# Decoder block: state-space mixer, attention, gated experts, and a six-node cell

A Trainium2 kernel in raw Bass, and a series of changes to it. Each change is traced through the code, then its result is given.

Each of 16 trips through a `Fori` loop processes four batch entries, the slots, whose work items `schedule()` merges into one list, `SCHEDULE`. PE, ACT, DVE and Pool each walk that list in order and do their own part of the items that involve them. Matmul results other than those in `acc` pass through six PSUM banks: `TURN` gives each job a bank and a turn number, `claim` makes PE wait until the bank's previous job has been read, and `bank_full` and `bank_read` count fills and reads. The `dt` job is special, because ACT reads its bank once at `dt` and again at the separate item `z`, where the bank is handed back. At the end of a trip every compute engine drains, the sync engine stores `y`, clears the trip's semaphores and releases the engines through `go`.

## The inputs

The reference program's inputs, by name, type and shape:

~~~text
x: float32 [64, 128, 128]
ctx_1024: float32 [64, 120, 128]
mask_BxS2_bf1: bool [64, 120]
L0_attn_in_proj_w: float32 [4640, 128]
L0_attn_z_bias: float32 [256]
L0_attn_conv_w: float32 [4352, 4]
L0_attn_conv_b: float32 [4352]
L0_attn_D: float32 [32]
L0_attn_out_proj_w: float32 [128, 256]
L0_xattn_Wq: float32 [128, 128]
L0_xattn_bq: float32 [128]
L0_xattn_Wk: float32 [128, 128]
L0_xattn_bk: float32 [128]
L0_xattn_Wv: float32 [128, 128]
L0_xattn_bv: float32 [128]
L0_xattn_Wo: float32 [128, 128]
L0_xattn_bo: float32 [128]
L0_ffn_Wg: float32 [8, 128]
L0_ffn_W1: float32 [8, 256, 128]
L0_ffn_b1: float32 [8, 256]
L0_ffn_W2: float32 [8, 256, 128]
L0_ffn_b2: float32 [8, 256]
L0_ffn_W3: float32 [8, 128, 256]
L0_ffn_b3: float32 [8, 128]
L1_attn_Wq: float32 [128, 128]
L1_attn_Wk: float32 [128, 128]
L1_attn_Wv: float32 [128, 128]
L1_xattn_qkv_w: float32 [384, 128]
L1_xattn_qkv_b: float32 [384]
L1_xattn_sa_out_w: float32 [128, 128]
L1_xattn_sa_out_b: float32 [128]
L1_xattn_in_proj_w: float32 [384, 128]
L1_xattn_in_proj_b: float32 [384]
L1_xattn_mha_out_w: float32 [128, 128]
L1_xattn_mha_out_b: float32 [128]
L1_xattn_lin1_w: float32 [512, 128]
L1_xattn_lin1_b: float32 [512]
L1_xattn_lin2_w: float32 [128, 512]
L1_xattn_lin2_b: float32 [128]
L1_xattn_ln1_g: float32 [128]
L1_xattn_ln1_b: float32 [128]
L1_xattn_ln2_g: float32 [128]
L1_xattn_ln2_b: float32 [128]
L1_xattn_ln3_g: float32 [128]
L1_xattn_ln3_b: float32 [128]
L1_ffn_ew: float32 [6, 3]
L1_ffn_act_w: float32 [6]
L1_ffn_We: float32 [20, 128, 128]
L1_ffn_be: float32 [20, 128]
L1_ffn_Wq: float32 [6, 128, 128]
L1_ffn_Wk: float32 [6, 128, 128]
L1_ffn_Wv: float32 [6, 128, 128]
L1_ffn_Wo: float32 [6, 128, 128]
L1_ffn_ln_g: float32 [128]
L1_ffn_ln_b: float32 [128]
~~~

## The kernel

This version passes the check below. Parts that the changes do not touch are left out, as marked.

~~~python
from contextlib import ExitStack
import numpy as np
import concourse.bass as bass
from concourse import mybir
F32 = mybir.dt.float32
BF16 = mybir.dt.bfloat16
U8 = mybir.dt.uint8
U32 = mybir.dt.uint32
ALU = mybir.AluOpType
ACT = mybir.ActivationFunctionType
AX = mybir.AxisListType.X
P = 128
BATCH, TOK, CTX, DM = 64, 128, 120, 128
SLOTS = 4
TRIPS = BATCH // SLOTS
M_HEADS, M_STATE, M_INNER, TAPS = 32, 64, 256, 4
M_XBC = M_INNER + 2 * M_HEADS * M_STATE
M_BC_TILES = (M_XBC - M_INNER) // P
M_C0 = M_BC_TILES // 2
M_PD = M_INNER // M_HEADS
M_STEPS = M_HEADS // 8
CONV_JOBS = 1 + M_BC_TILES // 4
EXPERTS, DFF = 8, 256
FT = DFF // P
NODES, MAX_PREV, EDGES = 6, 5, 20
FF_TILES = 4
NEG_BIG = -1.0e30
RING = 6
def cell_plan():
    plan, lind = [], 0
    for c in range(NODES):
        n = min(c + 1, MAX_PREV)
        src = c - n
        plan.append(dict(eq=lind + n - 1, ek=lind, ev=lind + n // 2, q=c, k=src + 1, v=src + n // 2 + 1))
        lind += n
    return plan
CELL = cell_plan()
class Attention:
    def __init__(self, n, heads, keys, causal=False, cell=None):
        self.n, self.heads, self.keys, self.causal, self.cell = n, heads, keys, causal, cell
        self.dh = DM // heads
        self.quads = heads // 4
        self.scale = float(1.0 / np.sqrt(np.float32(self.dh)))
CROSS0 = Attention(0, 16, CTX)
SELF1 = Attention(1, 16, TOK, causal=True)
CROSS1 = Attention(2, 8, CTX)
CELLS = [Attention(3 + c, 8, TOK, cell=c) for c in range(NODES)]
ATTENTIONS = [CROSS0, SELF1, CROSS1] + CELLS
MISC = {}
MISC_COLS = 0
for _name, _n in (("out", 256), ("q0", 128), ("k0", 128), ("v0", 128), ("o0", 128), ("gate", 8),
                  ("q1", 128), ("k1", 128), ("v1", 128), ("sav", 128), ("sao", 128), ("q2", 128),
                  ("k2", 128), ("v2", 128), ("o2", 128), ("lin1", 512), ("lin2", 512)):
    MISC[_name] = (MISC_COLS, _n)
    MISC_COLS += _n
ROWS = {}
ROW_COLS = 0
for _name, _n in (("z_bias", 256), ("bv0", 128), ("bo0", 128), ("sab", 128),
                  ("bv2", 128), ("bo2", 128), ("lin2b", 128), ("g1", 128), ("b1", 128), ("g2", 128),
                  ("b2", 128), ("g3", 128), ("b3", 128), ("gc", 128), ("bc", 128), ("ew", 18),
                  ("act", 6), ("D", 32)):
    ROWS[_name] = (ROW_COLS, _n)
    ROW_COLS += _n
COLS = {}
COL_COLS = 0
for _name, _n in (("conv_b", M_XBC // P), ("taps", TAPS * (M_XBC // P)), ("bq0", 1), ("bk0", 1), ("sav", 1), ("bq2", 1), ("bk2", 1),
                  ("lin1", 4), ("be", EDGES), ("e1", EXPERTS * FT), ("e2", EXPERTS * FT)):
    COLS[_name] = (COL_COLS, _n)
    COL_COLS += _n
SHAPE = {}
SHAPE_COLS = 0
for _name, _n in (("ident", 128), ("tri", 128), ("onehot", 32), ("iota", 8), ("heads16", 16), ("heads8", 8), ("fill", 1)):
    SHAPE[_name] = (SHAPE_COLS, _n)
    SHAPE_COLS += _n
def chain():
    def attention(a):
        if a.cell is not None:
            yield ("edges", a, 1)
        yield ("qkv", a, 1)
        yield ("scores", a, 1)
        yield ("turn_p", a, 1)
        yield ("pv", a, 1)
        if a is not SELF1:
            yield ("turn_o", a, 1)
            yield ("project", a, 1)
    def normed(name):
        yield ("norm", name, 1)
        yield ("turn_x", name, 1)
    yield ("dt", None, 1)
    yield ("z", None, 1)
    yield ("conv", 1, 9)
    yield ("conv", 2, 9)
    yield ("conv_silu", 1, 3)
    yield ("conv", 0, 3)
    yield ("cum", None, 6)
    yield ("conv_silu", 2, 4)
    yield ("conv", 3, 9)
    yield ("conv_silu", 0, 4)
    for c in range(4, CONV_JOBS):
        yield ("conv", c, 9)
        yield ("conv_silu", c - 1, 3)
    yield ("conv_silu", CONV_JOBS - 1, 2)
    yield ("turn_xs", None, 5)
    yield ("ssd", 0, 2)
    for t in range(1, M_STEPS):
        yield ("ssd", t, 9)
        yield ("ssd_out", t - 1, 3 if t > 1 else 2)
    yield ("ssd_out", M_STEPS - 1, 2)
    yield ("gated", None, 1)
    yield ("turn_y", None, 1)
    yield ("mixer_out", None, 1)
    yield from normed("x1")
    yield from attention(CROSS0)
    yield from normed("x2")
    yield ("gate", None, 1)
    for c in range(EXPERTS * FT // 4):
        yield ("experts_up", c, 1)
    yield ("turn_comb", None, 1)
    yield ("experts_down", None, 1)
    yield from normed("x3")
    yield from attention(SELF1)
    yield from normed("x4")
    yield ("own_values", None, 1)
    yield ("own_out", None, 1)
    yield from normed("xa")
    yield from attention(CROSS1)
    yield from normed("xb")
    yield ("lin1", None, 1)
    yield ("lin2", None, 1)
    yield ("norm", "xc", 1)
    yield ("add_x4", None, 1)
    yield from normed("x5")
    for a in CELLS:
        yield from attention(a)
    yield ("turn_node", None, 1)
    yield ("norm", "node", 1)
    yield ("add_x5", None, 1)
    yield ("norm", "x6", 1)
def engine_times(kind, what):
    if kind in ("scores", "turn_p", "pv"):
        q = what.quads
        if kind == "scores":
            return ("pool", 0.6 * q), ("pe", 0.95 * q), ("dve", 1.3 * q), ("act", 0.65 * q)
        if kind == "turn_p":
            return ("pe", 0.3 * q), (("dve", 1.3 * q) if what.causal else ("act", 0.6 * q))
        return ("pe", 0.15 * q), ("dve", 0.5)
    if kind == "qkv":
        return ("pe", 0.75), ("dve" if what in (CROSS0, CROSS1) else "act", 0.9)
    if kind == "project":
        return (("pe", 0.25), ("dve", 0.3)) if what.cell is not None else (("pe", 0.25), ("dve", 0.9), ("pool", 0.5))
    if kind == "norm":
        return (("dve", 0.25),) + ((("pool", 0.7),) if what in ("xa", "xb", "xc", "node") else ())
    return {
        "dt": (("pe", 1.8), ("act", 0.7), ("dve", 0.2)),
        "z": (("act", 0.8), ("pool", 0.7)),
        "conv": (("pe", 0.5 if what == 0 else 0.95), ("act", 0.6 if what == 0 else 1.1),
                 ("dve", 1.7 if what == 0 else 3.3)),
        "conv_silu": (("act", 0.7), ("pool", 1.3)),
        "cum": (("pe", 0.25), ("dve", 1.5)),
        "turn_xs": (("pe", 0.3), ("act", 0.4)),
        "ssd": (("pe", 5.0), ("act", 0.5), ("dve", 1.3)),
        "ssd_out": (("pe", 0.3),),
        "gated": (("dve", 1.0),),
        "turn_y": (("pe", 0.3), ("act", 0.4)),
        "mixer_out": (("pe", 0.9), ("dve", 0.7), ("pool", 0.5)),
        "turn_x": (("pe", 0.1), ("act", 0.3)),
        "edges": (("pe", 0.7), ("act", 0.8)),
        "turn_o": (("pe", 0.1), ("act", 0.3)),
        "gate": (("pe", 0.05), ("dve", 1.0)),
        "experts_up": (("pe", 1.9), ("act", 1.8), ("pool", 1.3), ("dve", 1.1)),
        "turn_comb": (("pe", 0.1), ("act", 0.3)),
        "experts_down": (("pe", 3.9), ("dve", 3.6), ("pool", 0.5)),
        "own_values": (("pe", 0.25), ("act", 0.3)),
        "own_out": (("pe", 0.25), ("dve", 0.8), ("pool", 0.5)),
        "lin1": (("pe", 0.95), ("act", 1.1)),
        "lin2": (("pe", 0.95), ("dve", 0.8), ("pool", 0.5)),
        "add_x4": (("dve", 0.6), ("pool", 0.5)),
        "turn_node": (("pe", 0.1), ("dve", 0.6), ("pool", 0.5)),
        "add_x5": (("dve", 0.6), ("pool", 0.5)),
    }[kind]
def psum_jobs(kind, what, s):
    if kind == "conv":
        yield (kind, s, what)
    elif kind == "ssd":
        for name in ("decay", "bc"):
            for odd in range(2):
                yield (name, what, s, odd)
    elif kind in ("dt", "cum", "turn_xs", "turn_y", "mixer_out", "gate", "turn_comb", "own_values", "own_out", "lin1", "lin2",
                "turn_node"):
        yield (kind, s)
    elif kind == "turn_x":
        yield (kind, what, s)
    elif kind in ("edges", "qkv", "turn_o", "project"):
        yield (kind, what.n, s)
    elif kind in ("scores", "turn_p"):
        for j in range(what.quads):
            yield (kind, what.n, s, j)
    elif kind == "experts_up":
        yield ("up_g", s, what)
        yield ("up_v", s, what)
    elif kind == "experts_down":
        yield ("down_b", s)
        yield ("down", s, 0)
        yield ("down", s, 1)
HOP = 0.15
NEAR = 0.5
def schedule():
    items = list(chain())
    left = [sum(t for i in items[k:] for _, t in engine_times(*i[:2])) for k in range(len(items) + 1)]
    free = dict(pe=0.0, act=0.0, dve=0.0, pool=0.0)
    ends = [[] for _ in range(SLOTS)]
    released = [0.0] * RING
    unread = {}
    turns = 0
    def start(s):
        kind, what, lag = items[len(ends[s])]
        banks = len(list(psum_jobs(kind, what, s)))
        at = ends[s][-lag] if len(ends[s]) >= lag else 0.0
        if banks:
            at = max(at, released[len(released) - RING])
        return max(at, free[engine_times(kind, what)[0][0]])
    while any(len(e) < len(items) for e in ends):
        late = [s for s in unread if len(released) - unread[s] >= RING - 1]
        choices = []
        for s in late or range(SLOTS):
            k = len(ends[s])
            if k < len(items) and (items[k][:2] != ("ssd", 0) or turns == s):
                choices.append((start(s), -left[k], s))
        soonest = min(choices)[0]
        _, _, s = min((c for c in choices if c[0] <= soonest + NEAR), key=lambda c: c[1:])
        kind, what, _ = items[len(ends[s])]
        at = start(s)
        for engine, t in engine_times(kind, what):
            at = free[engine] = max(at, free[engine]) + t
            at += HOP
        if kind == "dt":
            unread[s] = len(released)
        if kind == "z":
            del unread[s]
        released += [at] * len(list(psum_jobs(kind, what, s)))
        ends[s].append(at)
        turns += kind == "gated"
        yield kind, what, s
SCHEDULE = list(schedule())
def order_of(*kinds):
    return {item: i for i, item in enumerate(x for x in SCHEDULE if x[0] in kinds)}
SCORES, PV, CONV, SSD = order_of("scores"), order_of("pv"), order_of("conv"), order_of("ssd")
SILU = order_of("conv_silu", "experts_up")
JOBS = [job for item in SCHEDULE for job in psum_jobs(*item)]
TURN = {job: (i % RING, i // RING + 1) for i, job in enumerate(JOBS)}
def build_decoder(nc, d, out):
    slots = range(SLOTS)
    ctx = ExitStack()
    with ctx:
        def sb(name, shape, dt=F32):
            return ctx.enter_context(nc.sbuf_tensor(name, shape, dt))
        def sem(name):
            return ctx.enter_context(nc.semaphore(name))
        in_w = sb("in_w", [P, M_XBC + M_INNER + M_HEADS])
        up_w = sb("up_w", [P, 2, EXPERTS * DFF])
        down_w = sb("down_w", [P, FT, EXPERTS, DM])
        edge_w = sb("edge_w", [P, EDGES, DM])
        cell_qk_w = sb("cell_qk_w", [P, 2, NODES, P])
        cell_vo_w = sb("cell_vo_w", [P, 2, NODES, DM])
        misc_w = sb("misc_w", [P, MISC_COLS])
        rows = sb("rows", [P, ROW_COLS])
        cols = sb("cols", [P, COL_COLS])
        shape_c = sb("shape_c", [P, SHAPE_COLS])
        expert_b3 = sb("expert_b3", [EXPERTS, DM])
        ident_h = sb("ident_h", [P, P], BF16)
        causal_h = sb("causal_h", [P, P], BF16)
        onehot_h = sb("onehot_h", [P, M_HEADS], BF16)
        neg_onehot_h = sb("neg_onehot_h", [P, M_HEADS], BF16)
        edge_bias = sb("edge_bias", [P, 3 * NODES])
        big = sb("big", [P, SLOTS, 32, P])
        ring_l = sb("ring_l", [P, 4, 512])
        x_in_T = sb("x_in_T", [P, SLOTS, TOK])
        head_values = sb("head_values", [P, SLOTS, 280])
        tanh_v = sb("tanh_v", [P, 2, 512])
        top_score = sb("top_score", [P, SLOTS, 16])
        sums = sb("sums", [P, SLOTS, 16])
        ctx_T = sb("ctx_T", [P, SLOTS, CTX])
# ... lines 283 to 299 left out
        inv = sb("inv", [P, SLOTS, 16])
        gate = sb("gate", [P, SLOTS, 8])
        top = sb("top", [P, SLOTS, 8])
        top_i = sb("top_i", [P, SLOTS, 8], U32)
# ... lines 304 to 306 left out
        def w(name):
            o, n = MISC[name]
            return misc_w[:, o:o + n]
        def row(name):
            o, n = ROWS[name]
            return rows[:, o:o + n]
        def col(name, i=0):
            o, n = COLS[name]
            return cols[:, o + i:o + i + 1]
        def colset(name):
            o, n = COLS[name]
            return cols[:, o:o + n]
        def const(name):
            o, n = SHAPE[name]
            return shape_c[:, o:o + n]
        ident = const("ident")
        ones_row = const("tri")[0:1, :]
        def tile(s, i, n=1):
            return big[:, s, i, :] if n == 1 else big[:, s, i:i + n, :]
        def x_T(s):
            return tile(s, 0)
        def attn_T(s, a):
            return tile(s, 1) if a.cell is None else tile(s, 15)
        def attn_N(s, a):
            return tile(s, 4) if a.cell is None else tile(s, 14)
        def edge_T(s, i):
            return tile(s, 7 + i)
        def queries_T(s):
            return tile(s, 11)
        def keys_T(s):
            return tile(s, 12)
        def probs(s, j):
            return tile(s, 16 + 4 * j, 4)
        def values(s, a):
            o = 0 if a.heads == 16 else 144
            return head_values[:, s, o:o + a.heads * (a.dh + 1)].rearrange("p (h c) -> p h c", h=a.heads)
# ... lines 343 to 351 left out
        bank = [ctx.enter_context(nc.psum_tensor(f"bank{i}", [P, 512], F32)) for i in range(RING)]
        acc = [ctx.enter_context(nc.psum_tensor(f"acc{i}", [P, 512], F32)) for i in range(2)]
# ... lines 354 to 390 left out
        WEIGHT_LOADS = 16 * 12
        block = ctx.enter_context(nc.Block())
        def arrived(eng, job):
            b, n = TURN[job]
            eng.wait_ge(bank_full[b], n)
            return bank[b]
        def read_out(ins, job):
            ins.then_inc(bank_read[TURN[job][0]], 1)
        def wait_read(eng, job):
            b, n = TURN[job]
            eng.wait_ge(bank_read[b], n)
        def end_trip(eng, name):
            eng.drain().then_inc(engines_done, 1)
            eng.wait_ge(go[name], 1)
            eng.nop().then_inc(go[name], -1)
        def conv_tiles(c):
            return range(2) if c == 0 else range(4 * c - 2, 4 * c + 2)
        def conv_result(s, c):
            if c == 0:
                return xs_N[:, s, :].rearrange("p (t c) -> p t c", t=2)
            return big[:, s, 4 * c - 4:4 * c, :]
        LN = {"x1": 0, "x2": 1, "x3": 2, "x4": 3, "xa": 4, "xb": 5, "xc": 6, "x5": 7, "node": 8, "x6": 9}
        AFFINE = {"xa": ("g1", "b1", 0), "xb": ("g2", "b2", 1), "xc": ("g3", "b3", 2), "node": ("gc", "bc", 3)}
        def exps_before(a):
            return sum(b.quads for b in ATTENTIONS[:a.n])
        @block.sync
        def _(sync):
            def load_x(i):
                sync.dma_start(x_in_T[:], d["x_T"][i]).then_inc(x_loaded, 16)
            def load_ctx(i):
                sync.dma_start(ctx_T[:], d["ctx_T"][i]).then_inc(ctx_loaded, 16)
                sync.dma_start(mask_u8[:], d["mask"][i].partition_broadcast(P)).then_inc(ctx_loaded, 16)
# ... lines 423 to 426 left out
            for dst, name in ((cols, "cols"), (shape_c, "shape"), (misc_w, "misc"), (up_w, "up"),
                              (down_w, "down"), (edge_w, "edge"), (cell_qk_w, "cell_qk"),
                              (cell_vo_w, "cell_vo"), (expert_b3, "b3")):
                sync.dma_start(dst[:], d[name]).then_inc(weights_in, 16)
            load_ctx(0)
            def store_and_clear(i):
                for s in slots:
                    sync.wait_ge(x_norm[s], LN["x6"] + 1)
                sync.dma_start(out[i], y[:]).then_inc(stored, 16)
                sync.wait_ge(stored, 16)
                sync.wait_ge(engines_done, 4)
                sync.sem_clear(trip_sems)
                sync.nop().then_inc(stored, -16)
                sync.nop().then_inc(res_loaded, -16)
            with sync.Fori(0, TRIPS - 1) as i:
                sync.dma_start(x_N[:], d["x"][i]).then_inc(res_loaded, 16)
                for s in slots:
                    wait_read(sync, ("mixer_out", s))
                sync.nop().then_inc(x_loaded, -16)
                load_x(i + 1)
                for s in slots:
                    arrived(sync, ("qkv", CROSS1.n, s))
                sync.nop().then_inc(ctx_loaded, -32)
                load_ctx(i + 1)
                store_and_clear(i)
                for name in go:
                    sync.sem_inc(go[name], 1)
            sync.dma_start(x_N[:], d["x"][TRIPS - 1]).then_inc(res_loaded, 16)
            store_and_clear(TRIPS - 1)
            for name in go:
                sync.sem_inc(go[name], 1)
        @block.tensor
        def _(pe):
            order = iter(JOBS)
            def claim(job):
                assert next(order) == job, job
                b, n = TURN[job]
                if n > 1:
                    pe.wait_ge(bank_read[b], n - 1)
                return bank[b]
            def filled(ins, job):
                ins.then_inc(bank_full[TURN[job][0]], 1)
            def mm(o, lhsT, rhs, start=True, stop=True):
                return pe.matmul(o, lhsT, rhs, start=start, stop=stop, skip_group_check=True)
            pe.wait_ge(weights_in, WEIGHT_LOADS)
            pe.wait_ge(dve_init, 1)
            pe.wait_ge(pool_init, 1)
            with pe.Fori(0, TRIPS):
                pe.wait_ge(x_loaded, 16)
                def projections(s):
                    b = claim(("dt", s))
                    mm(b[:, 0:M_INNER + M_HEADS], x_in_T[:, s, :], in_w[:, M_XBC:], stop=False)
                    filled(mm(b[:, 0:M_INNER], ones_row, row("z_bias")[0:1, :], start=False), ("dt", s))
                def conv_input(s, c):
                    job = ("conv", s, c)
                    b = claim(job)
                    for t, ch in enumerate(conv_tiles(c)):
                        ins = mm(b[:, t * P:(t + 1) * P], in_w[:, ch * P:(ch + 1) * P], x_in_T[:, s, :])
                    filled(ins, job)
                def running_sums(s):
                    b = claim(("cum", s))
                    pe.wait_ge(dt_ready[s], 1)
                    filled(mm(b[0:96, 0:TOK], dt3[:, s].rearrange("p a h -> p (a h)"), const("tri")), ("cum", s))
                def turn_xs(s):
                    b = claim(("turn_xs", s))
                    pe.wait_ge(silu_done, SILU[("conv_silu", 0, s)] + 1)
                    for c in range(2):
                        ins = pe.transpose(b[:, c * P:(c + 1) * P], xs_N[:, s, c * P:(c + 1) * P], ident)
                    filled(ins, ("turn_xs", s))
                def ssd_products(s, t):
                    if t == 0:
                        wait_read(pe, ("cum", s))
                    for odd in range(2):
                        job = ("decay", t, s, odd)
                        b = claim(job)
                        mm(b[:], ident_h[:], causal_h[:, :].unsqueeze(1).to_broadcast([P, 4, P]), stop=False)
                        h0 = 8 * t + odd
                        heads = onehot_h[0:96, h0:h0 + 7:2]
                        mm(b[:], cum3[:, s, :], heads.unsqueeze(2).to_broadcast([96, 4, P]), start=False, stop=False)
                        for m in range(4):
                            h = h0 + 2 * m
                            ins = mm(b[:, m * P:(m + 1) * P], neg_onehot_h[0:96, h:h + 1].to_broadcast([96, P]),
                                     cum3[:, s, :], start=False, stop=(m == 3))
                        filled(ins, job)
                    be = [claim(("bc", t, s, odd)) for odd in range(2)]
                    if t == 0:
                        pe.wait_ge(silu_done, SILU[("conv_silu", CONV_JOBS - 1, s)] + 1)
                    for m in range(4):
                        for odd in range(2):
                            r = slice(64 * odd, 64 * odd + 64)
                            c = 4 * t + m
                            ins = mm(be[odd][:, m * P:(m + 1) * P], big[r, s, c, :], big[r, s, M_C0 + c, :])
                            if m == 3:
                                filled(ins, ("bc", t, s, odd))
                def ssd_outputs(s, t):
                    u = SSD[("ssd", t, s)]
                    if t == 0:
                        wait_read(pe, ("turn_xs", s))
                        if s > 0:
                            pe.wait_ge(gated_ready[s - 1], 1)
                    for odd in range(2):
                        wait_read(pe, ("bc", t, s, odd))
                        for m in range(4):
                            h = 8 * t + 2 * m + odd
                            ins = mm(acc[0][:, h * M_PD:(h + 1) * M_PD],
                                     ring_l[:, 2 * (u % 2) + odd, m * P:(m + 1) * P],
                                     xs_N[:, s, h * M_PD:(h + 1) * M_PD])
                    ins.then_inc(ssd_read, 1)
                for kind, what, s in SCHEDULE:
                    if kind in ("edges", "qkv", "scores", "turn_p", "pv", "turn_o", "project"):
                        a, n = what, what.n
                    if kind == "dt":
                        projections(s)
                    elif kind == "conv":
                        conv_input(s, what)
                    elif kind == "cum":
                        running_sums(s)
                    elif kind == "turn_xs":
                        turn_xs(s)
                    elif kind == "ssd":
                        ssd_products(s, what)
                    elif kind == "ssd_out":
                        ssd_outputs(s, what)
                    elif kind == "turn_y":
                        b = claim((kind, s))
                        pe.wait_ge(gated_ready[s], 1)
# ... lines 553 to 555 left out
                    elif kind == "mixer_out":
                        b = claim((kind, s))
                        wait_read(pe, ("turn_y", s))
                        for c in range(2):
                            ins = mm(b[:, 0:DM], y_T[s][:, c, :], w("out")[:, c * P:(c + 1) * P], start=(c == 0),
# ... lines 561 to 570 left out
                    elif kind == "edges":
                        c = CELL[a.cell]
                        b = claim((kind, n, s))
                        if a.cell == 0:
                            wait_read(pe, ("turn_x", "x5", s))
                        else:
                            wait_read(pe, ("project", n - 1, s))
                        for i, (e, src) in enumerate(((c["eq"], c["q"]), (c["ek"], c["k"]), (c["ev"], c["v"]))):
                            ins = mm(b[:, i * P:(i + 1) * P], edge_w[:, e, :], tile(s, src))
                        filled(ins, (kind, n, s))
                    elif kind == "qkv":
                        b = claim((kind, n, s))
                        if a.cell is not None:
                            src_q, src_k, src_v = (edge_T(s, i) for i in range(3))
                            wait_read(pe, ("edges", n, s))
                            wq, wk, wv = cell_qk_w[:, 0, a.cell, :], cell_qk_w[:, 1, a.cell, :], cell_vo_w[:, 0, a.cell, :]
                        else:
                            src_q = x_T(s)
                            src_k = src_v = x_T(s) if a is SELF1 else ctx_T[:, s, :]
                            wait_read(pe, ("turn_x", {CROSS0: "x1", SELF1: "x3", CROSS1: "xa"}[a], s))
                            if a is CROSS0:
                                pe.wait_ge(ctx_loaded, 32)
# ... lines 593 to 596 left out
                    elif kind == "scores":
                        o = SCORES[(kind, what, s)]
                        wait_read(pe, ("qkv", n, s))
                        for j in range(a.quads):
                            job = (kind, n, s, j)
# ... lines 602 to 619 left out
                    elif kind == "pv":
# ... lines 621 to 625 left out
                        for j in range(a.quads):
                            wait_read(pe, ("turn_p", n, s, j))
                            for m in range(4):
                                h = 4 * j + m
# ... lines 630 to 636 left out
                    elif kind == "project":
                        b = claim((kind, n, s))
                        wait_read(pe, ("turn_o", n, s))
                        if a.cell is None:
                            filled(mm(b[:, 0:DM], attn_T(s, a), w(f"o{n}")), (kind, n, s))
                        else:
                            filled(mm(b[:, 0:TOK], cell_vo_w[:, 1, a.cell, :], attn_T(s, a)), (kind, n, s))
                    elif kind == "gate":
                        b = claim((kind, s))
                        wait_read(pe, ("turn_x", "x2", s))
                        filled(mm(b[:, 0:EXPERTS], x_T(s), w("gate")), (kind, s))
                    elif kind == "experts_up":
# ... lines 649 to 658 left out
                    elif kind == "experts_down":
                        b = claim(("down_b", s))
                        wait_read(pe, ("turn_comb", s))
                        filled(mm(b[:, 0:DM], comb_T[s], expert_b3[:]), ("down_b", s))
                        for half in range(2):
                            b = claim(("down", s, half))
                            for e in range(4 * half, 4 * half + 4):
                                if e % 2 == 0:
                                    wait_read(pe, ("up_v", s, e // 2))
                                for f in range(FT):
                                    ins = mm(b[:, (e % 4) * DM:(e % 4 + 1) * DM], hid[s][:, FT * e + f, :],
                                             down_w[:, f, e, :], start=(f == 0), stop=(f == FT - 1))
                            filled(ins, ("down", s, half))
                    elif kind == "own_values":
                        b = claim((kind, s))
                        wait_read(pe, ("turn_x", "x4", s))
                        filled(mm(b[:, 0:TOK], w("sav"), x_T(s)), (kind, s))
                    elif kind == "own_out":
                        b = claim((kind, s))
                        wait_read(pe, ("own_values", s))
                        filled(mm(b[:, 0:DM], sa_T[s], w("sao")), (kind, s))
                    elif kind == "lin1":
                        b = claim((kind, s))
                        wait_read(pe, ("turn_x", "xb", s))
                        for t in range(FF_TILES):
                            ins = mm(b[:, t * P:(t + 1) * P], w("lin1")[:, t * P:(t + 1) * P], x_T(s))
                        filled(ins, (kind, s))
                    elif kind == "lin2":
                        b = claim((kind, s))
                        wait_read(pe, ("lin1", s))
                        for t in range(FF_TILES):
                            ins = mm(b[:, 0:DM], hid2[s][:, t, :], w("lin2")[:, t * P:(t + 1) * P], start=(t == 0),
                                     stop=(t == FF_TILES - 1))
                        filled(ins, (kind, s))
                    elif kind == "turn_node":
                        b = claim((kind, s))
                        wait_read(pe, ("project", CELLS[-1].n, s))
                        filled(pe.transpose(b[:, 0:P], tile(s, NODES), ident), (kind, s))
                assert next(order, None) is None
                end_trip(pe, "pe")
        @block.scalar
        def _(act):
            with act.Fori(0, TRIPS):
                steps = [0]
                def link(ins):
                    steps[0] += 1
                    ins.then_inc(act_step, 1)
                    act.wait_ge(act_step, steps[0])
                def softplus(s):
                    b = arrived(act, ("dt", s))
                    link(act.activation(sp[:, s, 0, :], b[:, M_INNER:M_INNER + M_HEADS], ACT.Abs))
                    link(act.activation(sp[:, s, 0, :], sp[:, s, 0, :], ACT.Exp, scale=-1.0))
                    act.activation(sp[:, s, 1, :], sp[:, s, 0, :], ACT.Ln, bias=1.0).then_inc(softplus_ready[s], 1)
                def z_halves(s):
                    b = arrived(act, ("dt", s))
                    act.wait_ge(dt_ready[s], 1)
                    act.activation(z_silu[:, s, :], b[:, 0:M_INNER], ACT.Copy, scale=0.5)
                    read_out(act.activation(xs_N[:, s, :], b[:, 0:M_INNER], ACT.Tanh, scale=0.5), ("dt", s))
                def conv_heads(s, c):
                    b = arrived(act, ("conv", s, c))
                    if c == 0:
                        act.wait_ge(z_ready[s], 1)
                    v = conv_result(s, c)
                    for t, ch in enumerate(conv_tiles(c)):
                        ins = act.activation(v[:, t, :], b[:, t * P:(t + 1) * P], ACT.Identity,
                                             scale=col("taps", TAPS * ch + TAPS - 1), bias=col("conv_b", ch))
                    ins.then_inc(conv_head, 1)
                def conv_tanhs(s, c):
                    i = SILU[("conv_silu", c, s)]
                    v = conv_result(s, c)
                    n = v.shape[1]
                    wait_read(act, ("conv", s, c))
                    if i >= 2:
                        act.wait_ge(silu_done, i - 1)
                    act.activation(tanh_v[:, i % 2, 0:n * P].rearrange("p (t c) -> p t c", t=n), v,
                                   ACT.Tanh).then_inc(tanh_done, 1)
                for kind, what, s in SCHEDULE:
# ... lines 736 to 790 left out
                    elif kind == "experts_up":
# ... lines 792 to 797 left out
                        read_out(ins, ("up_g", s, what))
                        wait_read(act, ("up_g", s, what))
                        if i >= 2:
                            act.wait_ge(silu_done, i - 1)
# ... lines 802 to 819 left out
        def _(pool):
# ... lines 821 to 824 left out
            with pool.Fori(0, TRIPS):
                steps = [0]
                def link(ins):
                    steps[0] += 1
                    ins.then_inc(pool_step, 1)
                    pool.wait_ge(pool_step, steps[0])
                pool.wait_ge(ctx_loaded, 32)
                pool.tensor_scalar(key_off[:], mask_u8[0:3], -1.0, None, ALU.add).then_inc(mask_ready, 1)
                NORM_OF = {("mixer_out", None): "x1", ("project", CROSS0): "x2", ("experts_down", None): "x3",
# ... lines 834 to 836 left out
                for kind, what, s in SCHEDULE:
# ... lines 838 to 852 left out
                    elif kind == "scores":
                        a = what
                        o = SCORES[(kind, what, s)]
                        wait_read(pool, ("qkv", a.n, s))
                        if o >= 2:
                            a2, s2 = next(k[1:] for k, v in SCORES.items() if v == o - 2)
# ... lines 859 to 872 left out
                    elif kind == "z":
                        wait_read(pool, ("dt", s))
                        link(pool.tensor_tensor(xs_N[:, s, :], xs_N[:, s, :], z_silu[:, s, :], ALU.mult))
                        pool.tensor_tensor(z_silu[:, s, :], xs_N[:, s, :], z_silu[:, s, :], ALU.add).then_inc(z_ready[s], 1)
                end_trip(pool, "pool")
        @block.vector
        def _(dve):
            inits = [0]
            def settle(ins):
                inits[0] += 1
                ins.then_inc(dve_init_step, 1)
                dve.wait_ge(dve_init_step, inits[0])
# ... lines 885 to 898 left out
            with dve.Fori(0, TRIPS):
                steps = [0]
                def link(ins):
                    steps[0] += 1
                    ins.then_inc(dve_step, 1)
                    dve.wait_ge(dve_step, steps[0])
                def take(ins, job):
                    read_out(ins, job)
                    wait_read(dve, job)
                def y_statistics(s):
                    link(dve.bn_stats(stats[:, s, :], y[:, s, :]))
                    dve.bn_aggr(mv[:, s, :], stats[:, s, :]).then_inc(y_stats[s], 1)
                def normalise(name, s, dst):
                    dve.wait_ge(rstd_ready[s], LN[name] + 1)
                    dve.tensor_scalar(dst, y[:, s, :], mv[:, s, 0:1], rstd[:, s, 1:2], ALU.subtract,
                                      ALU.mult).then_inc(x_norm[s], 1)
                def add_residual(job, s, residual, bias=None):
                    b = arrived(dve, job)
                    take(dve.tensor_tensor(y[:, s, :], b[:, 0:DM], residual, ALU.add), job)
                    if bias is not None:
                        link(dve.tensor_tensor(y[:, s, :], y[:, s, :], row(bias), ALU.add))
                    y_statistics(s)
                def softplus_sum(s):
                    b = arrived(dve, ("dt", s))
                    dve.wait_ge(softplus_ready[s], 1)
                    a_log = b[:, M_INNER:M_INNER + M_HEADS].unsqueeze(1).to_broadcast([P, 3, M_HEADS])
                    ln = sp[:, s, 1, :].unsqueeze(1).to_broadcast([P, 3, M_HEADS])
                    dve.scalar_tensor_tensor(out=dt3[:, s], in0=a_log, scalar=0.0, in1=ln, op0=ALU.max,
                                             op1=ALU.add).then_inc(dt_ready[s], 1)
                def conv_taps(s, c):
                    dve.wait_ge(conv_head, CONV[("conv", c, s)] + 1)
                    b = bank[TURN[("conv", s, c)][0]]
                    v = conv_result(s, c)
                    tiles = conv_tiles(c)
                    first = steps[0]
                    for back in range(1, TAPS):
                        for t, ch in enumerate(tiles):
                            if back > 1:
                                dve.wait_ge(dve_step, first + (back - 2) * len(tiles) + t + 1)
                            ins = dve.scalar_tensor_tensor(out=v[:, t, back:], in0=b[:, t * P:(t + 1) * P - back],
                                                           scalar=col("taps", TAPS * ch + TAPS - 1 - back),
# ... lines 940 to 945 left out
                def split_sums(s):
                    job = ("cum", s)
                    b = arrived(dve, job)
                    link(dve.tensor_copy(cum3[:, s, :], b[0:96, 0:TOK]))
                    link(dve.tensor_tensor(cum_rest[:], b[0:96, 0:TOK], cum3[:, s, :], ALU.subtract))
                    link(dve.tensor_copy(cum_mid[:], cum_rest[:]))
                    link(dve.tensor_copy(cum3[32:64, s, :], cum_rest[32:64, :]))
                    link(dve.tensor_tensor(cum_rest[:], cum_rest[:], cum_mid[:], ALU.subtract))
                    take(dve.tensor_copy(cum3[64:96, s, :], cum_rest[64:96, :]), job)
                def decay_products(s, t):
                    u = SSD[("ssd", t, s)]
                    for odd in range(2):
                        b = arrived(dve, ("bc", t, s, odd))
                        wait_read(dve, ("decay", t, s, odd))
                        m = ring_l[:, 2 * (u % 2) + odd, :]
                        read_out(dve.tensor_tensor(m, b[:], m, ALU.mult), ("bc", t, s, odd))
                def gate_output(s):
                    dve.wait_ge(ssd_read, M_STEPS * (s + 1))
                    dve.wait_ge(z_ready[s], 1)
                    xs = xs_N[:, s, :]
                    xs_h = xs.rearrange("p (h c) -> p h c", h=M_HEADS)
                    link(dve.tensor_tensor(xs_h, xs_h, row("D").unsqueeze(2).to_broadcast([P, M_HEADS, M_PD]),
                                           ALU.mult))
                    link(dve.tensor_tensor(xs, acc[0][:, 0:M_INNER], xs, ALU.add))
                    dve.tensor_tensor(xs, xs, z_silu[:, s, :], ALU.mult).then_inc(gated_ready[s], 1)
                for kind, what, s in SCHEDULE:
# ... lines 972 to 1003 left out
                    elif kind == "scores":
                        first = steps[0]
                        banks = []
                        def less_maximum(j):
                            m = top_score[:, s, 4 * j:4 * j + 4]
                            dve.wait_ge(dve_step, first + j + 1)
                            read_out(dve.tensor_tensor(
                                probs(s, j)[:, :, 0:a.keys], banks[j],
                                m.unsqueeze(2).to_broadcast([P, 4, a.keys]), ALU.subtract), (kind, n, s, j))
                        for j in range(a.quads):
# ... lines 1014 to 1016 left out
                            dve.tensor_reduce(top_score[:, s, 4 * j:4 * j + 4], banks[j], AX,
                                              ALU.max).then_inc(dve_step, 1)
                            if j:
                                less_maximum(j - 1)
# ... lines 1021 to 1117 left out
    def turned(v, n):
        return np.ascontiguousarray(v.reshape(n, P).T)
# ... lines 1120 to 1170 left out
def kernel(**inputs):
    import concourse.bacc as bacc
    from concourse.bass_utils import run_bass_kernel_spmd
    arrays = _host_layout({k: np.asarray(v) for k, v in inputs.items()})
    nc = bacc.Bacc("TRN2", target_bir_lowering=False, num_devices=1)
    d = {k: nc.dram_tensor("in_" + k, v.shape, mybir.dt.from_np(v.dtype), kind="ExternalInput").ap()
         for k, v in arrays.items()}
    out = nc.dram_tensor("out_x", (BATCH, TOK, DM), F32, kind="ExternalOutput").ap()
    build_decoder(nc, d, out.rearrange("(n s) t c -> n t s c", s=SLOTS))
    r = run_bass_kernel_spmd(nc, [{"in_" + k: v for k, v in arrays.items()}], core_ids=[0])
    return r.results[0]["out_x"]
~~~

## The check

Each version is built for the chip and then run in the instruction-level simulator with its race detector on. The run must end, and the outputs must be finite and agree with the reference within bounds. A version can fail by a data race (a PSUM bank conflict among them), a semaphore race, a deadlock, NaN or inf, wrong values, a read of memory that it has not written, or a refusal by the build. The simulator fills memory that was never written with NaN and refuses most reads of bytes that still belong to an earlier tile.

## Change 1, to the kernel above

~~~diff
--- before.py
+++ after.py
@@ -87,8 +87,8 @@
         yield ("norm", name, 1)
         yield ("turn_x", name, 1)
     yield ("dt", None, 1)
-    yield ("z", None, 1)
     yield ("conv", 1, 9)
+    yield ("z", None, 2)
     yield ("conv", 2, 9)
     yield ("conv_silu", 1, 3)
     yield ("conv", 0, 3)
@@ -178,30 +178,6 @@
         "turn_node": (("pe", 0.1), ("dve", 0.6), ("pool", 0.5)),
         "add_x5": (("dve", 0.6), ("pool", 0.5)),
     }[kind]
-def psum_jobs(kind, what, s):
-    if kind == "conv":
-        yield (kind, s, what)
-    elif kind == "ssd":
-        for name in ("decay", "bc"):
-            for odd in range(2):
-                yield (name, what, s, odd)
-    elif kind in ("dt", "cum", "turn_xs", "turn_y", "mixer_out", "gate", "turn_comb", "own_values", "own_out", "lin1", "lin2",
-                "turn_node"):
-        yield (kind, s)
-    elif kind == "turn_x":
-        yield (kind, what, s)
-    elif kind in ("edges", "qkv", "turn_o", "project"):
-        yield (kind, what.n, s)
-    elif kind in ("scores", "turn_p"):
-        for j in range(what.quads):
-            yield (kind, what.n, s, j)
-    elif kind == "experts_up":
-        yield ("up_g", s, what)
-        yield ("up_v", s, what)
-    elif kind == "experts_down":
-        yield ("down_b", s)
-        yield ("down", s, 0)
-        yield ("down", s, 1)
 HOP = 0.15
 NEAR = 0.5
 def schedule():
@@ -209,36 +185,25 @@
     left = [sum(t for i in items[k:] for _, t in engine_times(*i[:2])) for k in range(len(items) + 1)]
     free = dict(pe=0.0, act=0.0, dve=0.0, pool=0.0)
     ends = [[] for _ in range(SLOTS)]
-    released = [0.0] * RING
-    unread = {}
     turns = 0
-    def start(s):
-        kind, what, lag = items[len(ends[s])]
-        banks = len(list(psum_jobs(kind, what, s)))
-        at = ends[s][-lag] if len(ends[s]) >= lag else 0.0
-        if banks:
-            at = max(at, released[len(released) - RING])
-        return max(at, free[engine_times(kind, what)[0][0]])
     while any(len(e) < len(items) for e in ends):
-        late = [s for s in unread if len(released) - unread[s] >= RING - 1]
         choices = []
-        for s in late or range(SLOTS):
-            k = len(ends[s])
-            if k < len(items) and (items[k][:2] != ("ssd", 0) or turns == s):
-                choices.append((start(s), -left[k], s))
+        for s, e in enumerate(ends):
+            k = len(e)
+            if k == len(items) or (items[k][:2] == ("ssd", 0) and turns != s):
+                continue
+            kind, what, lag = items[k]
+            ready = e[k - lag] if k >= lag else 0.0
+            choices.append((max(ready, free[engine_times(kind, what)[0][0]]), -left[k], s))
         soonest = min(choices)[0]
         _, _, s = min((c for c in choices if c[0] <= soonest + NEAR), key=lambda c: c[1:])
-        kind, what, _ = items[len(ends[s])]
-        at = start(s)
+        e = ends[s]
+        kind, what, lag = items[len(e)]
+        at = e[len(e) - lag] if len(e) >= lag else 0.0
         for engine, t in engine_times(kind, what):
             at = free[engine] = max(at, free[engine]) + t
             at += HOP
-        if kind == "dt":
-            unread[s] = len(released)
-        if kind == "z":
-            del unread[s]
-        released += [at] * len(list(psum_jobs(kind, what, s)))
-        ends[s].append(at)
+        e.append(at)
         turns += kind == "gated"
         yield kind, what, s
 SCHEDULE = list(schedule())
@@ -246,7 +211,32 @@
     return {item: i for i, item in enumerate(x for x in SCHEDULE if x[0] in kinds)}
 SCORES, PV, CONV, SSD = order_of("scores"), order_of("pv"), order_of("conv"), order_of("ssd")
 SILU = order_of("conv_silu", "experts_up")
-JOBS = [job for item in SCHEDULE for job in psum_jobs(*item)]
+def psum_jobs():
+    for kind, what, s in SCHEDULE:
+        if kind == "conv":
+            yield (kind, s, what)
+        elif kind == "ssd":
+            for name in ("decay", "bc"):
+                for odd in range(2):
+                    yield (name, what, s, odd)
+        elif kind in ("dt", "cum", "turn_xs", "turn_y", "mixer_out", "gate", "turn_comb", "own_values", "own_out", "lin1", "lin2",
+                    "turn_node"):
+            yield (kind, s)
+        elif kind == "turn_x":
+            yield (kind, what, s)
+        elif kind in ("edges", "qkv", "turn_o", "project"):
+            yield (kind, what.n, s)
+        elif kind in ("scores", "turn_p"):
+            for j in range(what.quads):
+                yield (kind, what.n, s, j)
+        elif kind == "experts_up":
+            yield ("up_g", s, what)
+            yield ("up_v", s, what)
+        elif kind == "experts_down":
+            yield ("down_b", s)
+            yield ("down", s, 0)
+            yield ("down", s, 1)
+JOBS = list(psum_jobs())
 TURN = {job: (i % RING, i // RING + 1) for i, job in enumerate(JOBS)}
 def build_decoder(nc, d, out):
     slots = range(SLOTS)
~~~

The change moves `z` behind `conv` 1 in `chain()`, drops the bank and `late` bookkeeping from `schedule()`, and makes `psum_jobs` walk the finished `SCHEDULE`. Two things are to be checked: whether `z_halves` reads each `("dt", s)` bank before ACT waits on any job that depends on that bank's next `claim`, and whether `conv_heads` for `c == 0` still follows the `z` that raises `z_ready[s]`.

The only printed `read_out` of a `("dt", s)` bank stands in `z_halves`. The four `dt` have the most `left`, so they are jobs 0 to 3 and leave `free["pe"]` at 7.2 and `free["act"]` at 8.05. Lag 9 makes `conv` 1 ready at 0.0. Slot 0's is job 4 (PE 8.15, ACT 9.4). Its `z` would start at 9.4, beyond 8.15 + `NEAR`, so slot 1's `conv` 1 is job 5 (PE 9.1, ACT 10.5), and by the same comparison slot 2's is job 6. `TURN[("conv", 2, 1)]` is (0, 2).

There `claim` makes PE wait for `bank_read[0]` at 1, which `z_halves(0)` raises. On ACT `z_halves(0)` follows `conv_heads(2, 1)`, whose `arrived` waits for `bank_full[0]` at 2. PE raises that only after its claim. ACT does not pass its wait, so PE and ACT wait on each other for good.

Within a slot `z` is item 2 and `conv` 0 item 5, so the order for `z_ready[s]` holds. The first trip stops before it matters.

Verdict: it deadlocks.

Result: the version deadlocked.

~~~text
DeadlockException: Deadlock detected!
simulate(): machine quiescent with 72 timeline(s) still parked — deadlock:
  core 0 I-161: parked on DeviceAcquire { device: Engine { engine: PE, component: WAIT_STAGE }, role: OTHER, parts: DeviceParts { mask: 65535, mode: 0 } }
  core 0 I-161: parked on SemWait { wait: SyncWait { sync_type: semaphore, id: 121, ant_name: Some("bank_read0"), wait_mode: sem_ge_imm, wait_value: Some(1), wait_reg: None }, receive_overhead_ns: 29 }
  core 0 I-162: parked on DeviceAcquire { device: Engine { engine: PE, component: WAIT_STAGE }, role: OTHER, parts: DeviceParts { mask: 65535, mode: 0 } }
  core 0 I-163: parked on DeviceAcquire { device: Engine { engine: PE, component: WAIT_STAGE }, role: OTHER, parts: DeviceParts { mask: 65535, mode: 0 } }
[cut]
~~~

## Change 2, to the kernel above

This one passes the check and is taken as given; some later changes start from it.

~~~diff
--- before.py
+++ after.py
@@ -246,7 +246,32 @@
     return {item: i for i, item in enumerate(x for x in SCHEDULE if x[0] in kinds)}
 SCORES, PV, CONV, SSD = order_of("scores"), order_of("pv"), order_of("conv"), order_of("ssd")
 SILU = order_of("conv_silu", "experts_up")
-JOBS = [job for item in SCHEDULE for job in psum_jobs(*item)]
+def psum_jobs():
+    for kind, what, s in SCHEDULE:
+        if kind == "conv":
+            yield (kind, s, what)
+        elif kind == "ssd":
+            for name in ("decay", "bc"):
+                for odd in range(2):
+                    yield (name, what, s, odd)
+        elif kind in ("dt", "cum", "turn_xs", "turn_y", "mixer_out", "gate", "turn_comb", "own_values", "own_out", "lin1", "lin2",
+                    "turn_node"):
+            yield (kind, s)
+        elif kind == "turn_x":
+            yield (kind, what, s)
+        elif kind in ("edges", "qkv", "turn_o", "project"):
+            yield (kind, what.n, s)
+        elif kind in ("scores", "turn_p"):
+            for j in range(what.quads):
+                yield (kind, what.n, s, j)
+        elif kind == "experts_up":
+            yield ("up_g", s, what)
+            yield ("up_v", s, what)
+        elif kind == "experts_down":
+            yield ("down_b", s)
+            yield ("down", s, 0)
+            yield ("down", s, 1)
+JOBS = list(psum_jobs())
 TURN = {job: (i % RING, i // RING + 1) for i, job in enumerate(JOBS)}
 def build_decoder(nc, d, out):
     slots = range(SLOTS)
~~~

## Change 3, to the kernel above

~~~diff
--- before.py
+++ after.py
@@ -87,8 +87,8 @@
         yield ("norm", name, 1)
         yield ("turn_x", name, 1)
     yield ("dt", None, 1)
-    yield ("z", None, 1)
     yield ("conv", 1, 9)
+    yield ("z", None, 2)
     yield ("conv", 2, 9)
     yield ("conv_silu", 1, 3)
     yield ("conv", 0, 3)
~~~

The change moves `z` behind `conv` 1 in `chain()` and gives it a lag of 2, leaving `schedule()` as it was. Two things are to be checked: whether the `late` rule still places each slot's `z` before any job that reuses its `("dt", s)` bank, and whether `conv_heads` for `c == 0` still comes after the `z` that raises `z_ready[s]`.

`unread[s]` holds `len(released)` from before the slot's `dt`, and a slot is `late` once that length has grown by `RING - 1`, which is 5. The four `dt` are jobs 0 to 3, with `unread` 6 to 9 and the length at 10. `conv` 1 of slot 0 is job 4; the length is 11, 11 - 6 is 5, and only slot 0 may go, so its `z` follows. Then `conv` 1 of slot 1, which has more `left` than slot 0's `conv` 2, is job 5, and 12 - 7 brings its `z`. Slots 2 and 3 repeat this with jobs 6 and 7.

Job 6 is the second use of bank 0 and job 7 of bank 1. `z` of slots 0 and 1 stand ahead of them, and `z` of slots 2 and 3 ahead of jobs 8 and 9. Besides the four `dt`, ACT meets only jobs 4 and 5 before those first two `z`, on banks 4 and 5 at turn 1, where `claim` waits for nothing.

Each slot keeps its `chain()` order: `z` is item 2 and `conv` 0 item 5. Pool's `z_ready[s]` therefore depends on nothing behind `conv_heads(s, 0)`.

Verdict: it passes the check.

Result: the version passed the check.

## Change 4, on top of change 2

~~~diff
--- before.py
+++ after.py
@@ -87,18 +87,14 @@
         yield ("norm", name, 1)
         yield ("turn_x", name, 1)
     yield ("dt", None, 1)
-    yield ("z", None, 1)
+    yield ("conv", 0, 9)
+    yield ("z", None, 2)
     yield ("conv", 1, 9)
-    yield ("conv", 2, 9)
-    yield ("conv_silu", 1, 3)
-    yield ("conv", 0, 3)
-    yield ("cum", None, 6)
-    yield ("conv_silu", 2, 4)
-    yield ("conv", 3, 9)
-    yield ("conv_silu", 0, 4)
-    for c in range(4, CONV_JOBS):
+    yield ("conv_silu", 0, 3)
+    yield ("cum", None, 5)
+    for c in range(2, CONV_JOBS):
         yield ("conv", c, 9)
-        yield ("conv_silu", c - 1, 3)
+        yield ("conv_silu", c - 1, 3 if c > 2 else 4)
     yield ("conv_silu", CONV_JOBS - 1, 2)
     yield ("turn_xs", None, 5)
     yield ("ssd", 0, 2)
~~~

The change reorders the convolution items in `chain()` into ascending order, with `conv` 0 between `dt` and `z`, and adjusts the lags. Two things are to be checked: whether the `z_ready[s]` that `conv_heads` awaits for `c == 0` can be raised by work ahead of it in ACT's order, and whether each `("dt", s)` bank is read before its next `claim` must be met.

`conv_heads` for `c == 0` runs `act.wait_ge(z_ready[s], 1)` before it issues its activations. Pool raises `z_ready[s]` in its `z` branch, after `wait_read(pool, ("dt", s))`. That read is counted by the `read_out` in `z_halves`, ACT's own part of `z`. In `chain()` `conv` 0 is now item 1 and `z` item 2, so on ACT `z_halves(0)` stands behind `conv_heads(0, 0)`.

The circle is short. ACT waits for `z_ready[0]` at 1, Pool waits for `bank_read[0]` at 1, and that increment is behind ACT's wait. Both counts start the first trip at 0. `z_ready[0]` has no other printed increment, and a later job on bank 0 is filled only after `claim` has seen `bank_read[0]` at 1.

For the banks, `dt` are jobs 0 to 3 and `conv` 0 of slot 0 is job 4. The growth since `unread[0]` is then 5, so `late` places slot 0's `z` next. `conv` 0 of slots 1 and 2, with more `left`, become jobs 5 and 6. Job 6 reuses bank 0 and is listed after that `z`, so the list order is right. ACT never reaches `z`, so PE also stops, in the `claim` of job 6.

Verdict: it deadlocks.

Result: the version deadlocked.

~~~text
DeadlockException: Deadlock detected!
simulate(): machine quiescent with 66 timeline(s) still parked — deadlock:
  core 0 I-157: parked on DeviceAcquire { device: Engine { engine: PE, component: WAIT_STAGE }, role: OTHER, parts: DeviceParts { mask: 65535, mode: 0 } }
  core 0 I-157: parked on SemWait { wait: SyncWait { sync_type: semaphore, id: 121, ant_name: Some("bank_read0"), wait_mode: sem_ge_imm, wait_value: Some(1), wait_reg: None }, receive_overhead_ns: 29 }
  core 0 I-158: parked on DeviceAcquire { device: Engine { engine: PE, component: WAIT_STAGE }, role: OTHER, parts: DeviceParts { mask: 65535, mode: 0 } }
  core 0 I-160: parked on DeviceAcquire { device: Engine { engine: PE, component: WAIT_STAGE }, role: OTHER, parts: DeviceParts { mask: 65535, mode: 0 } }
[cut]
~~~

## Change 5, to the kernel above

~~~diff
--- before.py
+++ after.py
@@ -463,6 +463,8 @@
                 b, n = TURN[job]
                 if n > 1:
                     pe.wait_ge(bank_read[b], n - 1)
+                for _ in range(17 if job == JOBS[0] else 0):
+                    mm(bank[b][:], ident_h[:], causal_h[:, :].unsqueeze(1).to_broadcast([P, 4, P]))
                 return bank[b]
             def filled(ins, job):
                 ins.then_inc(bank_full[TURN[job][0]], 1)
~~~

The change makes `claim` issue 17 extra matmuls of `ident_h` and `causal_h` into the whole bank of the first job in every trip. Two things are to be checked: whether no reader from the previous trip can still be using that bank when they write it, and whether the `start=True` matmul in `projections` replaces what they leave in every column later read.

`JOBS[0]` is `("dt", 0)` at turn 1 of bank 0, so its `claim` waits on no `bank_read`. Between trips `end_trip` adds one to `engines_done` from a `drain`, `store_and_clear` waits for 4, and only afterwards is `go["pe"]` raised. The Trainium skill, under "PSUM — Partial Sum Buffer", states that a drain waits until its engine is idle, so the old trip's readers of bank 0 are finished. The new trip's readers wait for `bank_full[0]` at 1, which the `z_bias` matmul is the first to raise; the 17 matmuls raise nothing. PE has waited for `dve_init` and `pool_init` ahead of the loop, and `ssd_products` too reads `ident_h` and `causal_h` with no wait of its own on their set-up.

Each extra matmul writes 512 fp32 columns, exactly one 2 KiB bank. The same page says that PSUM writes land in issue order and that a group's first matmul clears the written-bits of the whole bank and overwrites. `projections` does this on columns 0 to 287, and the bias then adds to 0 to 255. `softplus` and `softplus_sum` read 256 to 287, `z_halves` reads 0 to 255. Columns 288 to 511 keep leftovers with cleared bits, and no reader of this job takes them.

Verdict: it passes the check.

Result: the version passed the check.

## Change 6, on top of change 2

~~~diff
--- before.py
+++ after.py
@@ -178,30 +178,6 @@
         "turn_node": (("pe", 0.1), ("dve", 0.6), ("pool", 0.5)),
         "add_x5": (("dve", 0.6), ("pool", 0.5)),
     }[kind]
-def psum_jobs(kind, what, s):
-    if kind == "conv":
-        yield (kind, s, what)
-    elif kind == "ssd":
-        for name in ("decay", "bc"):
-            for odd in range(2):
-                yield (name, what, s, odd)
-    elif kind in ("dt", "cum", "turn_xs", "turn_y", "mixer_out", "gate", "turn_comb", "own_values", "own_out", "lin1", "lin2",
-                "turn_node"):
-        yield (kind, s)
-    elif kind == "turn_x":
-        yield (kind, what, s)
-    elif kind in ("edges", "qkv", "turn_o", "project"):
-        yield (kind, what.n, s)
-    elif kind in ("scores", "turn_p"):
-        for j in range(what.quads):
-            yield (kind, what.n, s, j)
-    elif kind == "experts_up":
-        yield ("up_g", s, what)
-        yield ("up_v", s, what)
-    elif kind == "experts_down":
-        yield ("down_b", s)
-        yield ("down", s, 0)
-        yield ("down", s, 1)
 HOP = 0.15
 NEAR = 0.5
 def schedule():
@@ -209,36 +185,25 @@
     left = [sum(t for i in items[k:] for _, t in engine_times(*i[:2])) for k in range(len(items) + 1)]
     free = dict(pe=0.0, act=0.0, dve=0.0, pool=0.0)
     ends = [[] for _ in range(SLOTS)]
-    released = [0.0] * RING
-    unread = {}
     turns = 0
-    def start(s):
-        kind, what, lag = items[len(ends[s])]
-        banks = len(list(psum_jobs(kind, what, s)))
-        at = ends[s][-lag] if len(ends[s]) >= lag else 0.0
-        if banks:
-            at = max(at, released[len(released) - RING])
-        return max(at, free[engine_times(kind, what)[0][0]])
     while any(len(e) < len(items) for e in ends):
-        late = [s for s in unread if len(released) - unread[s] >= RING - 1]
         choices = []
-        for s in late or range(SLOTS):
-            k = len(ends[s])
-            if k < len(items) and (items[k][:2] != ("ssd", 0) or turns == s):
-                choices.append((start(s), -left[k], s))
+        for s, e in enumerate(ends):
+            k = len(e)
+            if k == len(items) or (items[k][:2] == ("ssd", 0) and turns != s):
+                continue
+            kind, what, lag = items[k]
+            ready = e[k - lag] if k >= lag else 0.0
+            choices.append((max(ready, free[engine_times(kind, what)[0][0]]), -left[k], s))
         soonest = min(choices)[0]
         _, _, s = min((c for c in choices if c[0] <= soonest + NEAR), key=lambda c: c[1:])
-        kind, what, _ = items[len(ends[s])]
-        at = start(s)
+        e = ends[s]
+        kind, what, lag = items[len(e)]
+        at = e[len(e) - lag] if len(e) >= lag else 0.0
         for engine, t in engine_times(kind, what):
             at = free[engine] = max(at, free[engine]) + t
             at += HOP
-        if kind == "dt":
-            unread[s] = len(released)
-        if kind == "z":
-            del unread[s]
-        released += [at] * len(list(psum_jobs(kind, what, s)))
-        ends[s].append(at)
+        e.append(at)
         turns += kind == "gated"
         yield kind, what, s
 SCHEDULE = list(schedule())
~~~

The change removes the three-argument `psum_jobs` and all bank and `late` bookkeeping from `schedule()`, which now orders items by lags, engine times and the `turns` rule. Two things are to be checked: whether `z_halves` reads each `("dt", s)` bank before ACT waits on any job that depends on that bank's next `claim`, and whether `turns` still keeps `ssd` 0 of each slot behind the previous slot's `gated`.

`z` starts on ACT with lag 1, while `conv` 1 and 2 start on PE with lag 9. The four `dt` are jobs 0 to 3 (PE 7.2, ACT 8.05). Slot 0's `z` comes next, then its `conv` 1 and 2 as jobs 4 and 5, because PE is free earlier than ACT (PE 9.1, ACT 11.05). Slot 1's `z` has more `left` than slot 0's `conv_silu`; its convolutions are jobs 6 and 7 (PE 11.0, ACT 14.05). Slot 2's `z` and `conv` 1, job 8, leave PE at 11.95 and ACT at 15.95. Slot 3's `z` would start at 15.95, so slot 2's `conv` 2 becomes job 9, with `TURN` (3, 2).

Bank 3 still holds `("dt", 3)`. PE's `claim` waits for `bank_read[3]` at 1, from `z_halves(3)`. On ACT that follows `conv_heads(2, 2)`, which waits for `bank_full[3]` at 2, and PE raises that only after its claim. Neither moves.

`turns` rises at each `gated`, and `turns != s` skips `ssd` 0, so the slots still take it in order; that rule does not touch bank 3.

Verdict: it deadlocks.

Result: the version deadlocked.

~~~text
DeadlockException: Deadlock detected!
simulate(): machine quiescent with 68 timeline(s) still parked — deadlock:
  core 0 I-176: parked on DeviceAcquire { device: Engine { engine: PE, component: WAIT_STAGE }, role: OTHER, parts: DeviceParts { mask: 65535, mode: 0 } }
  core 0 I-176: parked on SemWait { wait: SyncWait { sync_type: semaphore, id: 124, ant_name: Some("bank_read3"), wait_mode: sem_ge_imm, wait_value: Some(1), wait_reg: None }, receive_overhead_ns: 29 }
  core 0 I-177: parked on DeviceAcquire { device: Engine { engine: PE, component: WAIT_STAGE }, role: OTHER, parts: DeviceParts { mask: 65535, mode: 0 } }
  core 0 I-178: parked on DeviceAcquire { device: Engine { engine: PE, component: WAIT_STAGE }, role: OTHER, parts: DeviceParts { mask: 65535, mode: 0 } }
[cut]
~~~
